# A change to a kernel

A Trainium2 kernel in Tile for eight cores. Each change is traced through the code before it is run; then its result is given, and at the end why.

## The inputs

From the reference program:

~~~python
kernel_name = 'mk_adj_preln_d1_adj_r2_568cc6'
_drawn_inputs = setup_float32
def setup_float32(seed: int=0):
    np.random.seed(seed)
    _w = jnp.asarray
    def _rec_inputs():
        import jax
        import jax.numpy as jnp
        _gk = jax.random.key(0)
        x = 7.22e-05 + 1 * jax.random.normal(jax.random.fold_in(_gk, 1), (4096, 256), jnp.float32)
        _a = jax.random.bernoulli(jax.random.fold_in(_gk, 2), 0.000488281, (4096, 4096))
        _a = jnp.logical_or(_a, jnp.eye(4096, dtype=bool))
        _af = _a.astype(jnp.float32)
        _af = _af * jax.random.uniform(jax.random.fold_in(_gk, 3), (4096, 4096), jnp.float32, 0.05, 1)
        adj = _af
        return (x, adj)
    x, adj = _rec_inputs()
    def _L0_gnn_setup():
        import jax, jax.numpy as jnp
        import numpy as np
        N = 8192
        F_IN = 256
        F_OUT = 256
        key = jax.random.key(0)
        k = jax.random.split(key, 6)
        h = jax.random.normal(k[0], (N, F_IN), dtype=jnp.float32)
        adj = jax.random.uniform(k[1], (N, N), dtype=jnp.float32)
        W_neigh = jax.random.normal(k[2], (F_OUT, F_IN), dtype=jnp.float32) * (1.0 / np.sqrt(F_IN))
        b_neigh = jax.random.normal(k[3], (F_OUT,), dtype=jnp.float32) * 0.01
        W_self = jax.random.normal(k[4], (F_OUT, F_IN), dtype=jnp.float32) * (1.0 / np.sqrt(F_IN))
        b_self = jax.random.normal(k[5], (F_OUT,), dtype=jnp.float32) * 0.01
        return {'h': h, 'adj': adj, 'W_neigh': W_neigh, 'b_neigh': b_neigh, 'W_self': W_self, 'b_self': b_self}
    _L0_gnn_all = _L0_gnn_setup()
    _L0_gnn_in = {k: v for k, v in _L0_gnn_all.items() if k in ('W_neigh', 'b_neigh', 'W_self', 'b_self')}
    del _L0_gnn_all
    return {'x': x, 'adj': adj, 'L0_gnn_W_neigh': _L0_gnn_in['W_neigh'], 'L0_gnn_b_neigh': _L0_gnn_in['b_neigh'], 'L0_gnn_W_self': _L0_gnn_in['W_self'], 'L0_gnn_b_self': _L0_gnn_in['b_self']}
def setup_float32(seed=0):
    import zlib
    import numpy as np
    out = dict(_drawn_inputs(seed))
    spreads = {}
    factors = {'L0_gnn_b_neigh': 8.0, 'L0_gnn_b_self': 8.0}
    for name, (base, spread) in spreads.items():
        noise = np.random.default_rng([zlib.crc32(name.encode()), seed]).standard_normal(out[name].shape)
        drawn = base * np.exp(spread * noise) if base else spread * noise
        out[name] = jnp.asarray(drawn.astype(out[name].dtype))
    for name, factor in factors.items():
        out[name] = (out[name] * factor).astype(out[name].dtype)
    return out
def setup_inputs():
    return {k: jnp.asarray(v).astype(jnp.bfloat16) for k, v in setup_float32(0).items()}
~~~

## The kernel

This version passes the check below.

~~~python
import concourse.bass as bass
import concourse.tile as tile
from concourse import mybir
from concourse.libnrt import PhysicalAddress, get_dma_mask_from_physical, logical_to_physical_core_id
from concourse.masks import make_identity
BF = mybir.dt.bfloat16
F32 = mybir.dt.float32
I32 = mybir.dt.int32
ALU = mybir.AluOpType
ACTF = mybir.ActivationFunctionType
ENG = mybir.EngineType
NR = 8
ND = 4
F = 256
RPC = 512
NB = RPC // 128
GW = 258
PW = 258
SYNC = mybir.DependencyInfo(mybir.DependencyClass.Sync, mybir.DependencyReason.DATA)
def input_shard_spec():
    return {"x": (("core_a", "core_b", "hbm"), None), "adj": (None, "core_a")}
def phys_of(arm, rank):
    base = arm.logical - arm.logical % NR
    return logical_to_physical_core_id(base + rank, arm.node_id_4 & 1, trn_type="TRN2")
def kernel(tc, ins, outs):
    nc = tc.nc
    x, adj = ins["x"], ins["adj"]
    wn, bn = ins["L0_gnn_W_neigh"], ins["L0_gnn_b_neigh"]
    ws, bs = ins["L0_gnn_W_self"], ins["L0_gnn_b_self"]
    out = outs[0]
    with (
        tc.sbuf_pool(name="const", bufs=1) as cp,
        tc.sbuf_pool(name="work", bufs=2) as wp,
        tc.psum_pool(name="pacc", bufs=4) as pacc,
        tc.psum_pool(name="pt", bufs=2) as ptp,
        tc.psum_pool(name="pm", bufs=2) as pmp,
        tc.manual_schedule(engines={ENG.PE, ENG.Activation, ENG.DVE, ENG.Pool, ENG.SP}),
    ):
        xk = cp.tile([128, NB, F], BF, name="xk")
        xv = x.rearrange("(I m e) f -> I m (e f)", I=2, e=2)
        wnat = [cp.tile([128, 2, F], BF, name=f"wnat{w}") for w in range(2)]
        nc.sync.dma_start(out=xk[:, 0], in_=xv[0, :, 0:F])
        nc.scalar.dma_start(out=wnat[0][:, 0], in_=wn[0:128])
        nc.sync.dma_start(out=wnat[0][:, 1], in_=wn[128:256])
        A = [[[cp.tile([128, 8, cols], BF, name=f"A{h}{I}{c}") for c in range(RPC // cols)] for I in range(2)]
             for h, cols in enumerate((RPC // 2, RPC))]
        for arm in tc.SwitchCoreId([ENG.SP]):
            rank = arm.logical % NR
            for h in range(2):
                for I in range(2):
                    row = (rank if h else (rank + ND) % NR) * RPC + 256 * I
                    for c, a in enumerate(A[h][I]):
                        cols = a.shape[2]
                        for p in range(ND):
                            col = p * RPC + c * cols
                            nc.sync.dma_start(out=a[32 * p:32 * p + 32], in_=adj[row:row + 256, col:col + cols].rearrange("(r g) k -> r g k", g=8))
        warm = cp.tile([128, 512], BF, name="warm")
        nc.vector.memset(warm[:], 0.0)
        idb = cp.tile([128, 128], BF, name="idb")
        make_identity(nc, idb[:])
        nc.gpsimd.dma_start(out=xk[:, 1], in_=xv[0, :, F:2 * F])
        nc.gpsimd.dma_start(out=xk[:, 2:4].rearrange("p e f -> p (e f)"), in_=xv[1])
        b2 = cp.tile([2, F], BF, name="b2")
        ones = cp.tile([2, 128], BF, name="ones")
        nc.vector.memset(ones[:], 1.0)
        GO = cp.tile([128, NB, GW], BF, name="GO")
        nc.gpsimd.memset(GO[:, :, F:GW], 1.0)
        nc.gpsimd.dma_start(out=wnat[1][:], in_=ws.rearrange("(b p) f -> p b f", p=128))
        for b, bias in enumerate((bn, bs)):
            nc.gpsimd.dma_start(out=b2[b:b + 1, :], in_=bias.rearrange("(o f) -> o f", o=1))
        PS = [cp.tile([128, PW], BF, name=f"PS{j}") for j in range(NB)]
        deg = cp.tile([128, NB], F32, name="deg")
        epst = cp.tile([128, 1], F32, name="epst")
        tiny = cp.tile([128, 1], F32, name="tiny")
        nc.vector.memset(epst[:], 1e-5)
        nc.scalar.activation(tiny[:], epst[:], ACTF.Sqrt)
        pwarm = pacc.tile([128, 512], F32, name="pwarm", tag="acc")
        def keep_warm(n, cols=512):
            for _ in range(n):
                nc.tensor.matmul(pwarm[:, 0:cols], lhsT=warm[:, 0:128], rhs=warm[:, 0:cols], start=True, stop=True)
        keep_warm(5)
        stats = cp.tile([128, NB, 6], F32, name="stats")
        mv = cp.tile([128, NB, 2], F32, name="mv")
        rstd = cp.tile([128, NB], F32, name="rstd")
        h = cp.tile([128, NB, F], BF, name="h")
        def stat(i):
            nc.vector.bn_stats(out=stats[:, i], in_=xk[:, i])
        def aggregate(i):
            nc.vector.bn_aggr(out=mv[:, i], in_=stats[:, i])
        def center(i, mean=None):
            mean = mv[:, i, 0:1] if mean is None else mean
            nc.vector.tensor_scalar(out=h[:, i], in0=xk[:, i], scalar1=mean, scalar2=0.0, op0=ALU.subtract, op1=ALU.max)
        def deviation(b, e=None):
            e = b + 1 if e is None else e
            nc.scalar.activation(rstd[:, b:e], mv[:, b:e, 1], ACTF.Sqrt, bias=epst[:], scale=1.0)
        def reciprocal_std(b, e=None):
            e = b + 1 if e is None else e
            nc.vector.reciprocal(rstd[:, b:e], rstd[:, b:e])
        wT = [cp.tile([128, 2, F], BF, name=f"wT{w}") for w in range(2)]
        def w_transpose(w, ob, evac=nc.scalar.copy):
            pw = pacc.tile([128, 2, 128], BF, name="pw", tag="acc")
            for fh in range(2):
                nc.tensor.transpose(pw[:, fh], wnat[w][:, ob, fh * 128:(fh + 1) * 128], idb[:])
            evac(wT[w][:, :, ob * 128:(ob + 1) * 128], pw[:])
        hT = cp.tile([128, 2, NB, 128], BF, name="hT")
        def h_transpose(i, evac=nc.scalar.copy):
            ph = ptp.tile([128, 2, 128], BF, name="ph", tag="t")
            for fh in range(2):
                nc.tensor.transpose(ph[:, fh], h[:, i, fh * 128:(fh + 1) * 128], idb[:])
            evac(hT[:, :, i], ph[:])
        def project(i, w, dst, pool=pmp, tag="m", parts=1):
            pg = pool.tile([128, F], F32, name="pg", tag=tag)
            for c in range(parts):
                cs = slice(c * F // parts, (c + 1) * F // parts)
                for fh in range(2):
                    nc.tensor.matmul(pg[:, cs], lhsT=hT[:, fh, i], rhs=wT[w][:, fh, cs], start=(fh == 0), stop=(fh == 1))
            nc.scalar.activation(dst, pg[:], ACTF.Copy, scale=rstd[:, i:i + 1])
        GM = [cp.tile([128, 4, GW], BF, name=f"GM{i}") for i in range(NB)]
        PT = [cp.tile([128, PW], BF, name=f"PT{j}") for j in range(NB)]
        OB = [[cp.tile([128, NR // n, F], BF, name=f"OB{j}{D}") for D in range(n)] for j, n in enumerate((1, 1, 1, 2))]
        with tc.collective(replica_groups=[list(range(NR))], shared_outs=[o[:] for o in GM + PT + sum(OB, [])], sems=NB + 2 + NB + 1 + 1) as cc:
            arrived_g, arrived_pt = cc.sems[0:NB], cc.sems[NB:NB + 2]
            arrived_ob = [cc.sems[6:7], cc.sems[7:8], cc.sems[8:9], cc.sems[9:11]]
            sent = cc.sems[11]
            def send_g(i):
                for arm in tc.SwitchCoreId([ENG.Pool]):
                    rank = arm.logical % NR
                    P = rank % ND
                    there = [PhysicalAddress.from_phys(phys_of(arm, rank - P + q)) for q in range(ND)]
                    def piece(u):
                        return ([GO[32 * u:32 * u + 32, i]],
                                [bass.Dst(GM[i][32 * P:32 * P + 32, u], rid=pa.rid, pnc=pa.pnc, write_sem=arrived_g[i].sem) for pa in there])
                    cc.remote_dma_fused([bass.RemoteDMATransfer(dma_engine_mask=0xFFFF, pieces=[piece(u) for u in range(4)])], local_sem=sent)
            AT = [[cp.tile([128, 8, 128], I32, name=f"AT{h}{i}") for i in range(NB)] for h in range(2)]
            def transpose_adj(h, i, I):
                parts = A[h][i // 2]
                src = parts[I if len(parts) == 2 else 0][:].bitcast(I32).rearrange("p (g e) (w c) -> p e w g c", e=2, c=32)[:, i % 2]
                if len(parts) == 1:
                    src = src[:, 4 * I:4 * I + 4]
                nc.vector.transpose(AT[h][i][:, 4 * I:4 * I + 4].rearrange("p w (r g) -> p w g r", g=4), src)
            selft = cp.tile([128, NB, F], F32, name="selft")
            def project_self(i):
                project(i, 1, selft[:, i], *((pmp, "m") if i >= 2 else (pacc, "acc")))
            mean0 = cp.tile([128, 1], F32, name="mean0")
            scaled = cp.tile([128, F], BF, name="scaled")
            nc.vector.tensor_scalar(out=scaled[:], in0=xk[:, 0], scalar1=1.0 / F, scalar2=0.0, op0=ALU.mult, op1=ALU.add, accum_out=mean0[:])
            center(0, mean0[:])
            w_transpose(0, 0)
            stat(0)
            h_transpose(0)
            aggregate(0)
            w_transpose(0, 1, nc.vector.tensor_copy)
            deviation(0)
            keep_warm(2, 128)
            stat(1)
            aggregate(1)
            reciprocal_std(0)
            center(1)
            deviation(1)
            project(0, 0, GO[:, 0, 0:F], parts=2)
            send_g(0)
            stat(2)
            reciprocal_std(1)
            aggregate(2)
            h_transpose(1)
            stat(3)
            center(2)
            project(1, 0, GO[:, 1, 0:F])
            send_g(1)
            aggregate(3)
            deviation(2, 4)
            center(3)
            h_transpose(2)
            h_transpose(3)
            reciprocal_std(2, 4)
            transpose_adj(0, 0, 0)
            project(2, 0, GO[:, 2, 0:F])
            send_g(2)
            transpose_adj(0, 1, 0)
            project(3, 0, GO[:, 3, 0:F])
            send_g(3)
            pb = pmp.tile([128, F], F32, name="pb", tag="m")
            nc.tensor.matmul(pb[:], lhsT=ones[:], rhs=b2[:], start=True, stop=True)
            bsum = cp.tile([128, F], F32, name="bsum")
            xb = cp.tile([128, NB, F], F32, name="xb")
            nc.scalar.copy(bsum[:], pb[:])
            for b in range(NB):
                nc.gpsimd.tensor_tensor(out=xb[:, b], in0=xk[:, b], in1=bsum[:], op=ALU.add)
            for ob in range(2):
                w_transpose(1, ob)
            for i in range(3):
                project_self(i)
            for j, I in ((0, 1), (1, 1), (2, 0), (3, 0), (2, 1), (3, 1)):
                transpose_adj(0, j, I)
            for i in range(NB):
                cc.wait_inc(arrived_g[i], 64, acquire=[GM[i][:]])
            def mm(acc, h, j, i, first, last, cols=(0, GW - 1)):
                for u in range(4):
                    lw = AT[h][j][:, 4 * (i // 2) + u].bitcast(BF).rearrange("p (r e) -> p r e", e=2)[:, :, i % 2]
                    nc.tensor.matmul(acc[:], lhsT=lw, rhs=GM[i][:, u, cols[0]:cols[1]], start=(first and u == 0), stop=(last and u == 3))
            def send_partial(j):
                for arm in tc.SwitchCoreId([ENG.Pool]):
                    rank = arm.logical % NR
                    p1 = phys_of(arm, rank ^ ND)
                    pa = PhysicalAddress.from_phys(p1)
                    cc.remote_dma(PT[j][:], PS[j][:], remote_sem=arrived_pt[j // 2], pid=pa.pnc, routing_id=pa.rid, dma_engine_mask=get_dma_mask_from_physical(arm.pa.phys, p1), local_sem=sent)
            def partial(j, acc):
                nc.scalar.copy(PS[j][:, 0:F], acc[:, 0:F])
                d, hi, lo = deg[:, j:j + 1], PS[j][:, F:F + 1], PS[j][:, F + 1:F + 2]
                nc.scalar.activation(d, acc[:, F:F + 1], ACTF.Identity, bias=epst[:], scale=1.0)
                nc.scalar.copy(hi, d)
                nc.scalar.activation(lo, hi, ACTF.Identity, bias=d, scale=-1.0)
                send_partial(j)
            acc = [pacc.tile([128, GW - 1], F32, name="acc", tag="acc") for _ in range(2)]
            for i in range(NB):
                for j in range(2):
                    mm(acc[j], 0, j, i, i == 0, i == NB - 1)
                if i == 1:
                    project_self(3)
            partial(0, acc[0])
            partial(1, acc[1])
            acc = [pacc.tile([128, GW - 1], F32, name="acc", tag="acc") for _ in range(2)]
            for I in range(2):
                for j in range(2):
                    for i in (2 * I, 2 * I + 1):
                        mm(acc[j], 0, j + 2, i, i == 0, i == NB - 1)
                    if I == 1:
                        partial(j + 2, acc[j])
            for i in range(NB):
                nc.vector.tensor_tensor(out=selft[:, i], in0=selft[:, i], in1=xb[:, i], op=ALU.add)
            outv = out.rearrange("(r I m e) f -> I e m r f", r=NR, I=2, e=2)
            def divide(j, sums, recip, cols):
                t = wp.tile([128, F], BF, name="t")
                n = cols[1] - cols[0]
                c = slice(*cols)
                nc.vector.scalar_tensor_tensor(out=t[:, 0:n], in0=sums, scalar=recip, in1=selft[:, j, c], op0=ALU.mult, op1=ALU.add)
                nc.vector.tensor_tensor(out=OB[j][0][:, 0, c], in0=t[:, 0:n], in1=xk[:, j, c], op=ALU.max)
            def gather_sums(j, a):
                rd = wp.tile([128, 1], F32, name="rd")
                num = wp.tile([128, F], F32, name="num")
                nc.vector.tensor_tensor(out=rd[:], in0=a[:, F:F + 1], in1=pdeg[:, j:j + 1], op=ALU.add)
                nc.vector.tensor_tensor(out=num[:], in0=a[:, 0:F], in1=PT[j][:, 0:F], op=ALU.add)
                nc.vector.reciprocal(rd[:], rd[:])
                return num, rd
            def finish(j, a):
                if j < 2:
                    num, rd = gather_sums(j, a)
                else:
                    num, rd = a, wp.tile([128, 1], F32, name="rd")
                    nc.vector.reciprocal(rd[:], a[:, F:F + 1])
                divide(j, num[:, 0:F], rd[:], (0, F))
                deliver(j)
            def finish_aside(j, a):
                num, rd = gather_sums(j, a)
                nc.scalar.activation(num[:], num[:], ACTF.Copy, scale=rd[:])
                t = wp.tile([128, F], BF, name="t")
                nc.gpsimd.tensor_tensor(out=t[:], in0=num[:], in1=selft[:, j], op=ALU.add)
                for b, I in ((2, 0), (2, 1)):
                    transpose_adj(1, b, I)
                nc.vector.tensor_tensor(out=OB[j][0][:, 0], in0=t[:], in1=xk[:, j], op=ALU.max)
                deliver(j)
            def deliver(j, last=False):
                n = len(OB[j])
                for arm in tc.SwitchCoreId([ENG.Pool, ENG.SP]):
                    rank = arm.logical % NR
                    p0 = phys_of(arm, 0)
                    if rank == 0:
                        for D in range(n):
                            group = range(NR // n * D, NR // n * (D + 1))
                            got = sum(get_dma_mask_from_physical(phys_of(arm, r), p0).bit_count() for r in group if r)
                            cc.wait_inc(arrived_ob[j][D], got, acquire=[OB[j][D][:]])
                            nc.sync.dma_start(out=outv[j // 2, j % 2, :, group.start:group.stop], in_=OB[j][D][:])
                    else:
                        pa = PhysicalAddress.from_phys(p0)
                        D, slot = divmod(rank, NR // n)
                        cc.remote_dma(OB[j][D][:, slot], OB[j][0][:, 0], remote_sem=arrived_ob[j][D], pid=pa.pnc, routing_id=pa.rid,
                                      dma_engine_mask=get_dma_mask_from_physical(arm.pa.phys, p0), local_sem=sent)
                    if last:
                        total = NB * 16 + NB * 8 + (NB * get_dma_mask_from_physical(arm.pa.phys, p0).bit_count() if rank else 0)
                        cc.wait_inc(sent, total, acquire_for_writing=[GO[:]] + [p[:] for p in PS] + [o[:] for o in sum(OB, [])], block_collective=True)
            for h in range(2):
                cc.wait_inc(arrived_pt[h], 16, acquire=[PT[2 * h][:], PT[2 * h + 1][:]])
            pdeg = cp.tile([128, NB], F32, name="pdeg")
            own = [pacc.tile([128, GW - 1], F32, name="acc", tag="acc") for j in range(NB)]
            for j, I in ((0, 0), (0, 1), (1, 0), (1, 1)):
                transpose_adj(1, j, I)
            for j in range(2):
                nc.gpsimd.tensor_tensor(out=pdeg[:, j:j + 1], in0=PT[j][:, F:F + 1], in1=PT[j][:, F + 1:F + 2], op=ALU.add)
            for j in range(NB - 1):
                if j == 2:
                    nc.tensor.matmul(own[j][:], lhsT=idb[:], rhs=PT[j][:, 0:F + 1], start=True, stop=False)
                    nc.tensor.matmul(own[j][:, F:F + 1], lhsT=idb[:], rhs=PT[j][:, F + 1:F + 2], start=False, stop=False)
                for i in range(NB):
                    mm(own[j], 1, j, i, j < 2 and i == 0, i == NB - 1)
                if j == 0:
                    finish_aside(j, own[j])
                else:
                    finish(j, own[j])
                if j == 1:
                    for I in range(2):
                        transpose_adj(1, 3, I)
            j = NB - 1
            low, high = own[j], pmp.tile([128, F // 2 + 1], F32, name="high", tag="m")
            cut = F // 2
            nc.tensor.matmul(high[:], lhsT=idb[:], rhs=PT[j][:, cut:F + 1], start=True, stop=False)
            nc.tensor.matmul(high[:, F - cut:], lhsT=idb[:], rhs=PT[j][:, F + 1:F + 2], start=False, stop=False)
            for i in range(NB):
                mm(high, 1, j, i, False, i == NB - 1, (cut, F + 1))
            nc.tensor.matmul(low[:, 0:cut], lhsT=idb[:], rhs=PT[j][:, 0:cut], start=True, stop=False)
            for i in range(NB):
                mm(low[:, 0:cut], 1, j, i, False, i == NB - 1, (0, cut))
            rd = wp.tile([128, 1], F32, name="rd")
            nc.vector.reciprocal(rd[:], high[:, F - cut:])
            divide(j, high[:, 0:F - cut], rd[:], (cut, F))
            divide(j, low[:, 0:cut], rd[:], (0, cut))
            deliver(j, last=True)
~~~

## The check

Each version is built for the chip and then run in the instruction-level simulator with its race detector on. The run must end, and the outputs must be finite and agree with the reference within bounds. A version can fail by a data race, a semaphore race, a deadlock, NaN or inf, wrong values, a read of memory that it has not written, or a refusal by the build. The simulator fills memory that was never written with NaN and refuses most reads of bytes that still belong to an earlier tile. Tile gives a tile its slot at its first write; tiles of one tag take their slots in the order in which the code first writes them, while other ready work may be reordered; a deadlock over slots is found when the kernel is built. The race detector takes semaphore waits and drains, with what follows from them, as order. Queue order serves between TensorE's matmuls and transposes, except in the row-tile case below; on another engine it does not order a compute instruction's write after an earlier compute instruction's read, whatever the distance. It also counts as data races, when nothing orders them, two engines on one PSUM bank and 32-partition quadrant, reads included; two matmuls from different row tiles of one tiling mode into one bank and quadrant; and two Pool instructions in which different Q7 cores both read or both write the same 16 partitions, the cores being counted from each operand's start partition. A wait on an engine's compute instruction covers its earlier compute instructions. Most reads of SBUF or PSUM bytes last written under another tensor's name are refused, padding included.

## Change 1, to the kernel above

~~~diff
--- before.py
+++ after.py
@@ -147,49 +147,38 @@
             center(0, mean0[:])
             w_transpose(0, 0)
             stat(0)
+            aggregate(0)
+            stat(1)
             h_transpose(0)
-            aggregate(0)
             w_transpose(0, 1, nc.vector.tensor_copy)
-            deviation(0)
             keep_warm(2, 128)
-            stat(1)
             aggregate(1)
-            reciprocal_std(0)
+            deviation(0, 2)
             center(1)
-            deviation(1)
+            reciprocal_std(0, 2)
             project(0, 0, GO[:, 0, 0:F], parts=2)
             send_g(0)
+            keep_warm(1, 128)
             stat(2)
-            reciprocal_std(1)
             aggregate(2)
-            h_transpose(1)
-            stat(3)
-            center(2)
+            h_transpose(1, nc.vector.tensor_copy)
             project(1, 0, GO[:, 1, 0:F])
             send_g(1)
+            center(2)
+            stat(3)
+            h_transpose(2)
             aggregate(3)
             deviation(2, 4)
             center(3)
-            h_transpose(2)
-            h_transpose(3)
             reciprocal_std(2, 4)
             transpose_adj(0, 0, 0)
             project(2, 0, GO[:, 2, 0:F])
             send_g(2)
-            transpose_adj(0, 1, 0)
-            project(3, 0, GO[:, 3, 0:F])
-            send_g(3)
-            pb = pmp.tile([128, F], F32, name="pb", tag="m")
-            nc.tensor.matmul(pb[:], lhsT=ones[:], rhs=b2[:], start=True, stop=True)
-            bsum = cp.tile([128, F], F32, name="bsum")
-            xb = cp.tile([128, NB, F], F32, name="xb")
-            nc.scalar.copy(bsum[:], pb[:])
-            for b in range(NB):
-                nc.gpsimd.tensor_tensor(out=xb[:, b], in0=xk[:, b], in1=bsum[:], op=ALU.add)
+            h_transpose(3)
             for ob in range(2):
                 w_transpose(1, ob)
-            for i in range(3):
-                project_self(i)
+            transpose_adj(0, 1, 0)
+            project_self(0)
             for j, I in ((0, 1), (1, 1), (2, 0), (3, 0), (2, 1), (3, 1)):
                 transpose_adj(0, j, I)
             for i in range(NB):
@@ -215,8 +204,19 @@
             for i in range(NB):
                 for j in range(2):
                     mm(acc[j], 0, j, i, i == 0, i == NB - 1)
-                if i == 1:
-                    project_self(3)
+                    if i == 0 and j == 0:
+                        project(3, 0, GO[:, 3, 0:F])
+                        send_g(3)
+                    if i < 2 and (i or j):
+                        project_self(2 * i + j)
+                    if i == 1 and j == 0:
+                        pb = ptp.tile([128, F], F32, name="pb", tag="t")
+                        nc.tensor.matmul(pb[:], lhsT=ones[:], rhs=b2[:], start=True, stop=True)
+                        bsum = cp.tile([128, F], F32, name="bsum")
+                        xb = cp.tile([128, NB, F], F32, name="xb")
+                        nc.scalar.copy(bsum[:], pb[:])
+                        for b in range(NB):
+                            nc.gpsimd.tensor_tensor(out=xb[:, b], in0=xk[:, b], in1=bsum[:], op=ALU.add)
             partial(0, acc[0])
             partial(1, acc[1])
             acc = [pacc.tile([128, GW - 1], F32, name="acc", tag="acc") for _ in range(2)]
~~~

### Trace

1. Hunks in diff order.
 - Prologue: `aggregate(0)` and `stat(1)` move before `h_transpose(0)`. `deviation(0, 2)` and `reciprocal_std(0, 2)` replace single-block calls on `mv` and `rstd`.
 - An extra `keep_warm(1, 128)` is added on `pwarm` (tag "acc").
 - `h_transpose(1, nc.vector.tensor_copy)` evacuates on VectorE. `center(2)`, `stat(3)` and `h_transpose(2)` are reordered.
 - `project(3, ...)`, `send_g(3)` and the `pb`/`bsum`/`xb` block leave the prologue. `h_transpose(3)` and `w_transpose(1, ob)` move, and `project_self(0)` stays.
 - The first main loop gains `project(3)` and `send_g(3)` at i=0, j=0; `project_self(2 * i + j)` for 1, 2, 3; and `pb` (now `ptp`, tag "t"), `bsum` and `xb` at i=1, j=0. This touches `arrived_g[3]`, `GO[:, 3]`, and tags m, t and acc.

2. Are the statistics written before they are read? `deviation(0, 2)` reads `mv[:, 0:2, 1]`. Its writers `aggregate(0)` and `aggregate(1)` both precede it in the code. It writes `rstd[:, 0:2]`; `reciprocal_std(0, 2)` rewrites that range, and then `project(0)` reads `rstd[:, 0:1]`. `center(1)` reads `mv[:, 1, 0:1]` and `xk[:, 1]`, both already written. `stat(3)` and `aggregate(3)` precede `deviation(2, 4)`, `center(3)` follows `aggregate(3)`, and `center(2)` precedes `h_transpose(2)`. ScalarE and VectorE dependencies here are ordinary tile accesses, so semaphores are generated. Closed.

3. Is `h_transpose(1, nc.vector.tensor_copy)` legal? It reads one bf16 PSUM tile and writes bf16 SBUF. The Trainium skill on PSUM allows VectorE reads of any dtype at a multiple of its element size. It is one input, with no GpSimd involved. Closed.

4. Tag "acc", four slots, in first-write order: pwarm, pw(0,0), pw(0,1), pw(1,0), pw(1,1), pg self 0, acc[0], acc[1], pg self 1, then the second `acc` pair. The fifth tile, pw(1,1), is the first to need a reused slot. `pwarm` is last used by `keep_warm(1, 128)`, before `w_transpose(1, 0)`, and can be released by then. At pg self 1 (i=0, j=1) the live tiles are acc[0], acc[1] and itself, and self 0 is evacuated by a ScalarE copy that needs nothing later. The second pair waits for self 1 and for `partial(0)`/`partial(1)` as needed; none of those reads the second pair. No slot cycle.

5. Tags "m" and "t", two slots each. "m": G projections 0, 1, 2, 3, then self 2, self 3, then `high`; each is evacuated directly by ScalarE. "t": ph 0, 1, 2, 3, then `pb`, of 256 × 4 = 1024 bytes, inside one 2 KiB bank. Banks: 4 + 2 + 2 = 8. `pb` is evacuated by `nc.scalar.copy(bsum[:], pb[:])`. No cycle and no space problem.

6. Could a projection inside the loop destroy an open accumulation? `project(3)` starts its group while acc[0] is open, and `first_mm` clears bits over its own bank and quadrants. `pg` lies in another bank from acc[0], since each PSUM tile is padded to a bank. The partial sums survive. Closed.

7. Are the self projections complete? i=0, j=0 gives none (`i or j` is false). i=0, j=1 gives 1; i=1, j=0 gives 2; i=1, j=1 gives 3. With `project_self(0)` outside, all four `selft` blocks exist before `selft + xb`. `wT[1]` is complete by both `w_transpose(1, ob)` calls, and `hT[:, :, 3]` by `h_transpose(3)`. `xb` is bound at i=1, j=0 and filled on Pool from two SBUF operands, `xk` and `bsum`; `pb` itself is read by ScalarE. The VectorE reads of `xb` come after the loop. Closed.

8. The remaining place is the G exchange. Before the change the code has `send_g(0)` to `send_g(3)`, then
 `cc.wait_inc(arrived_g[i], 64, acquire=[GM[i][:]])` for i = 0..3. After it, only sends 0, 1 and 2 precede those waits. `send_g(3)` comes later, inside
 `if i == 0 and j == 0:`. On every core the increments of `arrived_g[3]` come only from `write_sem=arrived_g[i].sem` in `send_g(3)` of the four ranks of its group, itself included. All eight cores run the same order, so none has sent piece 3 ahead of its own wait line.

9. Can the wait be passed without the send? The count is 64 and only the late sends feed it. If the wait occupies the same queue as the send, the cycle is complete: wait 3 needs 64, 64 needs `send_g(3)`, and `send_g(3)` stands behind wait 3. `send_g` uses `tc.SwitchCoreId([ENG.Pool])`. The engine of `wait_inc` is not printed. One hint: `deliver` lists `[ENG.Pool, ENG.SP]`, and its arms hold `wait_inc`, `remote_dma` and `nc.sync.dma_start`. A queued wait in those arms would therefore stand on Pool or SP. With Pool it is fatal; with SP, PE and Pool would still be free.

10. Would PE placement help? If waits were issued on PE at their line, the matmuls of `project(3)` would stand behind wait 3 on PE and the cycle would also close. If each wait is only a condition on the first reader of `GM[i]`, the first `mm` needs `arrived_g[0]` alone. That was sent before the waits. `project(3)` and `send_g(3)` then proceed, and `GM[3]` is first read at i=3. That reading gives no cycle: every core sends 0, 1 and 2 unconditionally, and all go on.

11. Does the send itself depend on the acquired tile? `bass.Dst(GM[i][32 * P:..., u], ...)` names `GM[3]` as destination after `acquire=[GM[i][:]]` named it. If destinations count as writes of the local tile, `send_g(3)` is ordered behind the acquire, and the cycle closes on whichever engine the wait sits. The lines defining this tracking are left out.

12. Other counts: `sent` still totals 4 × 16 for G plus the partials and outputs, because `send_g(3)` is moved, not dropped. It still reads `GO[:, 3]`, with its two ones columns from the early memset and its 256 values from `project(3)`. Remote writes into `GM[3]` carry their own `arrived_g[3]`, so no semaphore meets foreign increments.

13. Weighing: statistics, PSUM slots, accumulation groups and operands all close. The one serious exposure is the all-core inversion of `wait_inc(arrived_g[3])` and `send_g(3)`. It hangs if the wait is held at its printed position on Pool or PE, or if the send is ordered after the acquire. It passes only if the wait is deferred to the readers of `GM[3]` or stands on an otherwise idle queue, with the send's destination untracked. The forecast is a deadlock, with substantial doubt because the wait's placement is not printed.

Verdict before the run: it deadlocks (chance of passing: 43 in 100).

### Result

The version passed the check.

## Why change 1 passed

A near version read memory that it had not written, or went out of bounds:

~~~text
concourse.bass_interp.WorkerFailure: Worker process crashed during simulation: 1 (exit code 1), 2 (exit code 1), 3 (exit code 1), 4 (exit code 1), 5 (exit code 1), 6 (exit code 1), 7 (exit code 1), 8 (exit code 1)
Worker 1 raised RuntimeError: Attempt to read data for sbuf tensor selft_12475 (id: 55) accessed memory that's uninitialized
(The other workers' errors are in this exception's `raised`, and on stderr.)
~~~

From that version to this one:

~~~diff
--- before.py
+++ after.py
@@ -209,5 +209,5 @@
                         send_g(3)
                     if i < 2 and (i or j):
-                        project_self(1 + i + j)
+                        project_self(2 * i + j)
                     if i == 1 and j == 0:
                         pb = ptp.tile([128, F], F32, name="pb", tag="t")
~~~

The place most likely to break is the inversion: `cc.wait_inc(arrived_g[i], 64, acquire=[GM[i][:]])` now stands before `send_g(3)`. By settled fact, such a call without `block_collective=True` executes nothing and holds no engine; this core's later accesses of `GM[3]` wait. The first such read is `mm(acc[j], 0, j, i, i == 0, i == NB - 1)` at i = 3. `project(3, 0, GO[:, 3, 0:F])` and `send_g(3)` come at i = 0, j = 0, so the only matmuls ahead of them on TensorE that wait for an arrival are those on `GM[0]`, which need `arrived_g[0]`, fed by `send_g(0)`. No core's `send_g(3)` waits for `arrived_g[3]`; the pass agrees with that.

The second place is `project_self(2 * i + j)`. With i < 2 and (0, 0) skipped it gives 1, 2, 3, and `project_self(0)` stands outside, so `selft` is full before `in0=selft[:, i], in1=xb[:, i]`. In the near version `project_self(1 + i + j)` gives 2, 2, 3. Block 1 is never written, and the later read of `selft[:, 1]` is the one reported: "sbuf tensor selft_12475 (id: 55) accessed memory that's uninitialized".

On a chip. No chip run of this version is shown, and a pass in the simulator leaves that open.

The trace in hindsight. Step 13's forecast of a deadlock was wrong, and step 9 led to it: the condition in "If the wait occupies the same queue as the send, the cycle is complete" is not met, since this `wait_inc` sits in no engine's queue. The printed code points the other way: it passes `acquire=` buffers, and only the last call in `deliver` adds `block_collective=True`, which would be needless if every wait blocked. Step 10 found the right reading, first read at i = 3, yet step 13 gave it less weight. Step 11's fear that the send is ordered behind the acquire is answered by the pass: `send_g(3)` was reached on all cores.

Step 4 says the fifth "acc" tile is the first to reuse a slot. That is right (`pwarm`, pw, pw, pw, pw), but its list ends at the second `acc` pair and leaves out the four `own` tiles; selves 2 and 3 are on `pmp`, as step 5 has them. Step 5 is false on one tile: `high` is not evacuated by ScalarE but read by VectorE, in `nc.vector.reciprocal(rd[:], high[:, F - cut:])` and in `divide`; the slot order is unaffected. Step 7 counted the indices that the near version gets wrong, and closed them correctly.

To carry over. When a send moves below a non-blocking `wait_inc`, find this core's first later access of the acquired buffer and check that the send does not stand behind it. When calls move into a loop, list the indices they produce.
